# A change to a kernel

A Trainium2 kernel in raw Bass. Each change is traced through the code before it is run; then its result is given, and at the end why.

## The inputs

From the reference program:

~~~python
kernel_name = 'mk_perceiver_d2_seqx_r2_3d34b5'
~~~

The reference program's inputs, by name, type and shape:

~~~text
x: float32 [8, 64, 512]
ctx_1024: float32 [8, 1601, 512]
L0_xattn_q_w: float32 [512, 512]
L0_xattn_q_b: float32 [512]
L0_xattn_k_w: float32 [512, 512]
L0_xattn_k_b: float32 [512]
L0_xattn_v_w: float32 [512, 512]
L0_xattn_v_b: float32 [512]
L0_xattn_o_w: float32 [512, 512]
L0_xattn_o_b: float32 [512]
L0_attn_Wq: float32 [512, 1024]
L0_attn_Wk: float32 [512, 1024]
L0_attn_Wv: float32 [512, 1024]
L0_attn_Wo: float32 [1024, 512]
L0_attn_bo: float32 [512]
L0_ffn_w_gate: float32 [1408, 512]
L0_ffn_w_up: float32 [1408, 512]
L0_ffn_w_down: float32 [512, 1408]
L1_xattn_Wq: float32 [512, 512]
L1_xattn_bq: float32 [512]
L1_xattn_Wk: float32 [512, 512]
L1_xattn_bk: float32 [512]
L1_xattn_Wv: float32 [512, 512]
L1_xattn_bv: float32 [512]
L1_xattn_Wo: float32 [512, 512]
L1_xattn_bo: float32 [512]
L1_xattn_rel_k_table: float32 [65, 32]
L1_xattn_rel_v_table: float32 [65, 32]
L1_attn_ln1_g: float32 [512]
L1_attn_ln1_b: float32 [512]
L1_attn_ln2_g: float32 [512]
L1_attn_ln2_b: float32 [512]
L1_attn_time_decay: float32 [512]
L1_attn_time_first: float32 [512]
L1_attn_time_mix_k: float32 [512]
L1_attn_time_mix_v: float32 [512]
L1_attn_time_mix_r: float32 [512]
L1_attn_att_Wk: float32 [512, 512]
L1_attn_att_Wv: float32 [512, 512]
L1_attn_att_Wr: float32 [512, 512]
L1_attn_att_Wo: float32 [512, 512]
L1_attn_cm_k: float32 [512]
L1_attn_cm_r: float32 [512]
L1_attn_ffn_Wk: float32 [2048, 512]
L1_attn_ffn_Wr: float32 [512, 512]
L1_attn_ffn_Wv: float32 [512, 2048]
L1_ffn_Win: float32 [512, 64]
L1_ffn_bin_: float32 [64]
L1_ffn_W1: float32 [64, 16]
L1_ffn_b1: float32 [64, 16]
L1_ffn_W2: float32 [64, 16]
L1_ffn_b2: float32 [64]
L1_ffn_Wout: float32 [64, 512]
L1_ffn_bout: float32 [512]
~~~

## The kernel

This version passes the check below. Parts that the changes do not touch are left out, as marked.

~~~python
from contextlib import ExitStack
import numpy as np
import concourse.bass as bass
from concourse import mybir
from concourse.alu_op_type import AluOpType as ALU
ACT = mybir.ActivationFunctionType
AX = mybir.AxisListType
F32 = mybir.dt.float32
F32R = mybir.dt.float32r
U32 = mybir.dt.uint32
P = 128
B, SQ, D = 8, 64, 512
SK = 1601
TOK = B * SQ
NT = TOK // P
KC = D // P
NH = 16
# ... lines 18 to 40 left out
    def tensor(self, name, shape, dt=F32):
        t = self.nc.alloc_sbuf_tensor_at(name, shape, dt, offset=self.at)
        self.placed[name] = (self.at, shape)
        self.at += -(-4 * int(np.prod(shape[1:])) // 32) * 32
        return t
# ... lines 46 to 79 left out
    def tensor(self, pe, t, bank, src, ident):
        pe.wait_ge(self.tile_ready, t + 1)
        for c in range(KC):
            last = self.nc.tensor.transpose(bank[:, c * P:(c + 1) * P], src[:, t, c * P:(c + 1) * P], ident)
        last.then_inc(self.transposed, 1)
# ... lines 85 to 87 left out
def linear_to_tokens(nc, bank, xt, t, w, n0, n1, chunks=KC):
    for c in range(chunks):
        last = nc.tensor.matmul(bank[:, 0:n1 - n0], xt[:, c, t * P:(t + 1) * P], w[:, c, n0:n1],
                                start=(c == 0), stop=(c == chunks - 1))
    return last
def linear_to_features(nc, bank, w, g, xt, chunks=KC):
    for c in range(chunks):
        last = nc.tensor.matmul(bank, w[:, c, g * P:(g + 1) * P], xt[:, c, :], start=(c == 0), stop=(c == chunks - 1))
    return last
class Queries:
    def __init__(self, nc, s, turned, ready):
        self.nc, self.s, self.turned, self.ready = nc, s, turned, ready
    def scalar(self, act, t):
        act.wait_ge(self.turned, t + 1)
        for h in range(4):
            rows = slice(32 * h, 32 * h + 32)
            for b in range(2):
                self.nc.scalar.copy(self.s.BQ[rows, h // 2:HP:2, 2 * t + b, (h % 2) * SQ:(h % 2 + 1) * SQ],
                                    self.s.bank(4 + t)[rows, :].rearrange("p (g b q) -> p g b q", g=KC, b=2)[:, :, b, :]).then_inc(self.ready, 1)
    def tensor(self, pe, t):
        pe.wait_ge(self.ready, 8 * (t + 1))
def local_projections(nc, sem, s):
    with ExitStack() as ctx:
# ... lines 111 to 125 left out
        S = {n: sem("b1_" + n) for n in "x_hi x_lo k_hi k_lo v_hi v_lo q_hi q_lo xt_hi xt_lo".split()}
# ... lines 127 to 132 left out
        bank = s.bank
# ... lines 134 to 142 left out
        queries = Queries(nc, s, qt_ps, sem("bq0_in"))
        block = ctx.enter_context(nc.Block())
        @block.sync
        def _(sp):
            sp.dma_start(kvx[:], s.dram["ctx64"]).then_inc(l_ctx, 16)
            sp.dma_start(w0k[:], s.dram["w0k"]).then_inc(l_wk, 16)
            sp.dma_start(s.X[:], s.dram["x"]).then_inc(l_x, 16)
# ... lines 150 to 153 left out
            sp.dma_start(s.mask[:], s.dram["mask"]).then_inc(l_const, 16)
# ... lines 155 to 159 left out
        def _(pe):
# ... lines 161 to 174 left out
            def project(dst, x_hi, x_lo, n, t):
                return split_product(nc, dst, ((lambda c: x_hi[:, c, tile(t)], lambda c: x_lo[:, c, tile(t)]),
                                               (lambda c: hi[n][:, c, :], lambda c: lo[n][:, c, :])))
            pe.wait_ge(S["v_lo"], KC)
            for t in range(NT):
                project(bank(4 + t), hi["x"], lo["x"], "v", t).then_inc(kv_ps, 1)
# ... lines 181 to 185 left out
            for t in range(NT):
                pe.wait_ge(S["xt_lo"], t + 1)
                pe.wait_ge(kv_out, NT + t + 1)
                project(bank(4 + t), xt_hi, s.xt_lo, "q", t).then_inc(q_ps, 1)
# ... lines 190 to 192 left out
                for g in range(KC):
                    last = nc.tensor.transpose(bank(t)[:, g * P:(g + 1) * P], rk[:, t, g * P:(g + 1) * P], s.ident[:])
                last.then_inc(kt_ps, 1)
            for t in range(NT):
                pe.wait_ge(q_roped, t + 1)
                for g in range(KC):
                    last = nc.tensor.transpose(bank(4 + t)[:, g * P:(g + 1) * P], rq[:, t, g * P:(g + 1) * P], s.ident[:])
                last.then_inc(qt_ps, 1)
        @block.scalar
        def _(act):
            for n, loaded in (("x", l_ctx), ("k", l_wk), ("v", l_wv), ("q", l_wq)):
                act.wait_ge(loaded, 16)
                for c in range(KC):
                    nc.scalar.copy(hi[n][:, c], whole[n][:, c]).then_inc(S[n + "_hi"], 1)
            for t in range(NT):
                act.wait_ge(nm.transposed, t + 1)
                nc.scalar.copy(xt_hi[:, :, t * P:(t + 1) * P], bank(t).rearrange("p (c n) -> p c n", c=KC)).then_inc(S["xt_hi"], 1)
            for t in range(NT):
                act.wait_ge(kt_ps, t + 1)
                nc.scalar.copy(s.KT[:, 0:KC, t * P:(t + 1) * P],
                               bank(t).rearrange("p (g n) -> p g n", g=KC)).then_inc(kq_in, 1)
            act.wait_ge(bq_zero, 1)
            queries.scalar(act, 0)
        @block.gpsimd
        def _(pool):
            ch = Chain(pool, pl)
            ch.link(nc.gpsimd.memset(s.half[:], -0.5))
            nc.gpsimd.memset(s.BQ[:], 0.0).then_inc(bq_zero, 1)
            for t in range(NT):
                nm.pool(pool, t)
            pool.wait_ge(l_const, 16 * 7)
            for t in range(NT):
                pool.wait_ge(kv_out, t + 1)
                rotate(nc.gpsimd, ch, yk, rk, tk, t).then_inc(k_roped, 1)
                pool.wait_ge(k_roped, t + 1)
        @block.vector
        def _(dve):
            ch = Chain(dve, dv)
            def rest(n):
                for c in range(KC):
                    dve.wait_ge(S[n + "_hi"], c + 1)
                    nc.vector.tensor_tensor(lo[n][:, c], whole[n][:, c], hi[n][:, c].bitcast(F32), ALU.subtract).then_inc(S[n + "_lo"], 1)
            rest("x"), rest("k")
            dve.wait_ge(l_x, 16)
            nm.vector(dve, ch, s.X, s.XN)
            rest("v")
            dve.wait_ge(l_kb, 16)
            for t in range(NT):
                dve.wait_ge(kv_ps, t + 1)
                nc.vector.tensor_tensor(yk[:, t, :], bank(t), s.bias["kb"][:], ALU.add).then_inc(kv_out, 1)
            rest("q")
            dve.wait_ge(l_const, 16 * 7)
            for t in range(NT):
                dve.wait_ge(kv_ps, NT + t + 1)
                nc.vector.tensor_tensor(s.V[:, t, 0:D], bank(4 + t), s.bias["vb"][:], ALU.add).then_inc(kv_out, 1)
            for t in range(NT):
                dve.wait_ge(S["xt_hi"], t + 1)
                nc.vector.tensor_tensor(s.xt_lo[:, :, t * P:(t + 1) * P], bank(t).rearrange("p (c n) -> p c n", c=KC),
                                        xt_hi[:, :, t * P:(t + 1) * P].bitcast(F32), ALU.subtract).then_inc(S["xt_lo"], 1)
            for t in range(NT):
                dve.wait_ge(q_ps, t + 1)
                nc.vector.tensor_tensor(yq[:, t, :], bank(4 + t), s.bias["qb"][:], ALU.add).then_inc(q_out, 1)
                dve.wait_ge(q_out, t + 1)
                rotate(nc.vector, ch, yq, rq, tq, t).then_inc(q_roped, 1)
                dve.wait_ge(q_roped, t + 1)
    return queries
def small_attention(nc, sem, s, name, dh, scale, mask, w_out, out_bias, prefetch, at, nm, pt_at=None, beside=None, queries=None):
    with ExitStack() as ctx:
        m = Region(nc, at)
        sb = lambda n, shape: m.tensor(name + n, shape)
        per = P // dh
        groups = NH // per
        pairs_in_group = per // 2
        sc = s.XN[:].rearrange("p a n -> p (a n)").rearrange("p (t b h k) -> p t b h k", t=2, b=2, h=HP)
        pr = s.XT[:].rearrange("p a n -> p (a n)").rearrange("p (t h b k) -> p t h b k", t=2, h=HP, b=2)
        pT = (Region(nc, pt_at) if pt_at else m).tensor(name + "pT", [P, 2, HP, P])
        oT = sb("oT", [P, groups, TOK])
        mx, sm = sb("mx", [P, 2, 2, HP]), sb("sm", [P, 2, 2, HP])
        assert m.at <= nc.sbuf_usable_end
        s_ps, s_free, shifted, exped, p_ready = (sem(name + n) for n in ("s_ps", "s_free", "shifted", "exped", "p_ready"))
# ... lines 273 to 278 stand in the diff
            for n, dst, src in prefetch:
                sp.dma_start(dst, src).then_inc(s.loaded[n], 16)
        @block.tensor
        def _(pe):
# ... lines 283 to 293 stand in the diff
            def values(t):
# ... lines 295 to 302 stand in the diff
                pe.wait_ge(pt_out, t + 1)
                if t >= 1:
                    pe.wait_ge(o_out, t)
                for b in range(2):
                    for h in range(NH):
                        g, r = h // per, h % per * dh
                        last = nc.tensor.matmul(bank(4 + b)[r:r + dh, g * SQ:(g + 1) * SQ],
                                                s.V[b * SQ:(b + 1) * SQ, t, h * dh:(h + 1) * dh],
                                                pT[b * SQ:(b + 1) * SQ, t % 2, h // 2, h % 2 * SQ:(h % 2 + 1) * SQ],
                                                start=True, stop=True)
# ... lines 313 to 349 stand in the diff
                    dve.wait_ge(s_free, t + 1)
                    both = sc[:, t % 2]
                ch.link(nc.vector.tensor_reduce(mx[:, t % 2], both, AX.X, ALU.max))
                last = nc.vector.tensor_tensor(sc[:, t % 2], both, mx[:, t % 2].unsqueeze(3).broadcast_to([P, 2, HP, SQ]),
                                               ALU.subtract)
                last.then_inc(shifted, 1)
            def weigh(t):
                dve.wait_ge(exped, t + 1)
                ch.link(nc.vector.tensor_reduce(sm[:, t % 2], sc[:, t % 2], AX.X, ALU.add))
                ch.link(nc.vector.reciprocal(sm[:, t % 2], sm[:, t % 2]))
                if t >= 2:
                    dve.wait_ge(pt_ps, t - 1)
                nc.vector.tensor_tensor(pr[:, t % 2].rearrange("p h b k -> p b h k"), sc[:, t % 2],
                                        sm[:, t % 2].unsqueeze(3).broadcast_to([P, 2, HP, SQ]),
                                        ALU.mult).then_inc(p_ready, 1)
# ... lines 365 to 383 stand in the diff
            residual(NT - 1)
            nm.apply(dve, NT - 1, s.X, s.XN)
        @block.scalar
        def _(act):
            def exponentials(t):
                act.wait_ge(shifted, t + 1)
                nc.scalar.activation(sc[:, t % 2], sc[:, t % 2], ACT.Exp, scale=scale).then_inc(exped, 1)
            if queries:
                for t in range(1, NT):
                    queries.scalar(act, t)
            exponentials(0)
            for t in range(NT):
                if t + 1 < NT:
                    exponentials(t + 1)
                act.wait_ge(pt_ps, t + 1)
# ... lines 399 to 405 stand in the diff
                if beside:
                    beside.scalar(act, 2)
        @block.gpsimd
        def _(pool):
            for t in range(NT):
                nc.gpsimd.tensor_tensor(s.X[:, t, :], s.X[:, t, :], s.bias[out_bias][:], ALU.add).then_inc(xb_ready, 1)
            for t in range(NT):
                nm.pool(pool, t)
def split_product(nc, bank, parts, chunks=KC):
    (w_hi, w_lo), (x_hi, x_lo) = parts
    k = 0
    for w, x in ((w_hi, x_hi), (w_lo, x_hi), (w_hi, x_lo)):
        for c in range(chunks):
            last = nc.tensor.matmul(bank, w(c), x(c), start=(k == 0), stop=(k == 3 * chunks - 1))
            k += 1
    return last
GATE_GROUPS = ((0, 4), (4, 8), (8, IC))
GATE_ROWS = 4
WU_AHEAD = 5
class GateRounding:
    GRIDS = 4
    def __init__(self, nc, sem, s):
        self.nc, self.s, self.wg = nc, s, s.w["wg"]
        self.grids = Region(nc, s.xn_at).tensor("gate_grid", [P, self.GRIDS, D])
        self.loaded = [sem(f"gate_loaded{g}") for g in range(len(GATE_GROUPS))]
        self.divided, self.sized, self.added, self.rounded = (
            sem("gate_" + n) for n in ("divided", "sized", "added", "rounded"))
    def scale_of(self, r):
        return self.s.gate_scale[:, r].unsqueeze(2).broadcast_to([P, D // BLOCK, BLOCK])
    def load(self, sp):
        for g, (a, b) in enumerate(GATE_GROUPS):
            sp.dma_start(self.wg[:, a:b], self.s.dram["wg"][:, a:b]).then_inc(self.loaded[g], 16)
    def scales_of(self, dve, ch, g):
        v, (a, b) = self.nc.vector, GATE_GROUPS[g]
        dve.wait_ge(self.loaded[g], 16)
        for r in range(a, b):
            ch.add(v.tensor_reduce(self.s.gate_scale[:, r], blocks(self.wg[:, r]), AX.X, ALU.max, apply_absolute_value=True))
        ch.sync()
        sc, inv = self.s.gate_scale[:, a:b], self.s.gate_inverse[:, 0:b - a]
        ch.link(v.tensor_scalar(sc, sc, float(np.float32(1 / 6)), 1e-12, ALU.mult, ALU.max))
        ch.link(v.reciprocal(inv, sc))
        ch.link(v.tensor_scalar(inv, inv, -(1.0 - 2.0 ** -23), None, ALU.mult))
    def divide(self, dve, *rows):
        for r in rows:
            a = next(a for a, b in GATE_GROUPS if a <= r < b)
            inv = self.s.gate_inverse[:, r - a].unsqueeze(2).broadcast_to([P, D // BLOCK, BLOCK])
            self.nc.vector.tensor_tensor(blocks(self.wg[:, r]), blocks(self.wg[:, r]), inv, ALU.mult).then_inc(self.divided, 1)
    def size(self, act, r):
        act.wait_ge(self.divided, r + 1)
        if r >= self.GRIDS:
            act.wait_ge(self.rounded, r - self.GRIDS + 1)
        self.nc.scalar.activation(self.grids[:, r % self.GRIDS], self.wg[:, r], ACT.Abs, scale=WeightRounding.GRID).then_inc(self.sized, 1)
    def add(self, dve, *rows):
        for r in rows:
            q, grid = self.wg[:, r], self.grids[:, r % self.GRIDS]
            dve.wait_ge(self.sized, r + 1)
            self.nc.vector.scalar_tensor_tensor(q, grid, WeightRounding.GRID, q, ALU.max, ALU.add).then_inc(self.added, 1)
    def subtract(self, dve, *rows):
        for r in rows:
            q, grid = self.wg[:, r], self.grids[:, r % self.GRIDS]
            dve.wait_ge(self.added, r + 1)
            self.nc.vector.scalar_tensor_tensor(q, grid, WeightRounding.GRID, q, ALU.max, ALU.subtract).then_inc(self.rounded, 1)
    def join(self, dve, *rows):
        for r in rows:
            dve.wait_ge(self.rounded, r + 1)
            self.nc.vector.tensor_tensor(blocks(self.wg[:, r]), blocks(self.wg[:, r]), self.scale_of(r), ALU.mult)
def self_projections(nc, sem, s, nm):
    with ExitStack() as ctx:
        bq_zero = sem("bq1_zero")
        names = "k_ps k_out q_ps q_out v_ps v_out xt_hi xt_lo k_hi k_lo q_hi q_lo v_hi v_lo dve_step"
        S = {n: sem("b3_" + n) for n in names.split()}
        bank = s.bank
        m = Region(nc, s.tail)
        wk_hi, wq_hi = m.tensor("w1k_hi", [P, KC, 2 * D], F32R), m.tensor("w1q_hi", [P, KC, 2 * D], F32R)
        wv_hi = wk_hi
        xt_hi = Region(nc, s.bias_at).tensor("xt1_hi", [P, KC, TOK], F32R)
        xt_lo = s.xt_lo
        whole = {n: s.w["w1" + n] for n in "kqv"}
        hi = {"k": wk_hi, "q": wq_hi, "v": wv_hi}
        lo = {n: s.kept.rounded("w1" + n) for n in "kqv"}
# ... lines 486 to 500 left out
        def _(pool):
            nc.gpsimd.memset(s.BQ[:], 0.0).then_inc(bq_zero, 1)
# ... lines 503 to 523 left out
        def _(act):
# ... lines 525 to 542 left out
            for g in range(HP):
                rounded("v", g)
                act.wait_ge(S["q_ps"], g + 1)
                for h in range(2):
                    rows = slice(64 * h, 64 * h + 64)
                    nc.scalar.copy(s.BQ[rows, g, :, h * SQ:(h + 1) * SQ],
# ... lines 549 to 596 left out
class Fp4:
# ... lines 598 to 607 left out
    def divide(self, dve, ch, n, x):
# ... lines 609 to 611 left out
        ch.link(v.tensor_reduce(sc, x, AX.X, ALU.max, apply_absolute_value=True))
# ... lines 613 to 634 left out
class WeightRounding:
# ... lines 636 to 652 left out
    def vector(self, dve, ch, count):
        v = self.nc.vector
        for n in range(self.started, min(self.started + count, self.CHUNKS), 2):
# ... lines 656 to 660 left out
            for k in range(2):
                ch.add(v.tensor_reduce(self.scale_of(n + k), self.chunk(n + k), AX.X, ALU.max, apply_absolute_value=True))
# ... lines 663 to 697 left out
def fp4_layer(nc, sem, s, nm, after):
# ... lines 699 to 711 left out
    values = Region(nc, s.after_base)
    s.wv_hi, s.wv_lo = values.tensor("wv_hi", [P, KC, D], F32R), values.tensor("wv_lo", [P, KC, D], F32R)
    s.wv_end = values.at
# ... lines 715 to 727 left out
    g_ps, u_ps, silu_done, h_done, y_ps, x_done = (sem("b5_" + n) for n in ("g_ps", "u_ps", "silu", "h_done", "y_ps", "x_done"))
    bank = s.bank
# ... lines 730 to 742 left out
    groups = [([w[:, r, c * P:(c + 1) * P] for c in range(KC)], wT[:, :, r * P:(r + 1) * P])
              for w, wT in ((wg, wgT), (wu, wuT)) for r in range(IC)]
    WEIGHTS = len(groups)
    ends = []
    for name, j, _ in chunks:
        if name == "x":
            groups.append(([s.XN[:, j, c * P:(c + 1) * P] for c in range(KC)], s.XT[:, :, j * P:(j + 1) * P]))
        else:
            w, wT = (wd, wdT) if name == "d" else (h, hT)
            groups += [([w[:, j, c * P:(c + 1) * P] for c in range(c0, min(c0 + 4, IC))],
                        wT[:, c0:min(c0 + 4, IC), j * P:(j + 1) * P]) for c0 in range(0, IC, 4)]
        ends.append(len(groups))
# ... lines 755 to 763 left out
    with nc.Block() as block:
# ... lines 765 to 776 left out
        def _(dve):
            ch = Chain(dve, dv)
            def divide(n):
# ... lines 780 to 782 left out
                elif name == "d":
# ... lines 784 to 800 left out
            def residual(t):
                dve.wait_ge(y_ps, t + 1)
                nc.vector.tensor_tensor(s.X[:, t, :], s.X[:, t, :], bank(6 + t % 2), ALU.add).then_inc(x_done, 1)
                dve.wait_ge(x_done, t + 1)
                after.moments(ch, t, s.X)
            whole(X0)
            for k in by_vector:
                to = groups[k][1]
# ... lines 809 to 813 left out
            divide(H0 + 2), product(10), complete(H0 + 2), product(11), divide(H0 + 3), residual(0), complete(H0 + 3), residual(1)
            after.apply(dve, 0, s.X, s.XN)
# ... lines 816 to 818 left out
            residual(2)
            after.apply(dve, 1, s.X, s.XN)
            dve.wait_ge(s.l_wkv, 32)
            dve.wait_ge(turned, len(groups))
            nc.vector.tensor_copy(s.wv_hi[:], s.raw_wv[:]).then_inc(v_hi, 1)
            after.apply(dve, 2, s.X, s.XN)
            dve.wait_ge(v_hi, 1)
            nc.vector.tensor_tensor(s.wv_lo[:], s.raw_wv[:], s.wv_hi[:].bitcast(F32), ALU.subtract).then_inc(v_lo, 1)
            residual(3)
            after.apply(dve, 3, s.X, s.XN)
# ... lines 829 to 833 left out
        def _(act):
            def empty(ks):
                for k in ks:
                    to = groups[k][1]
# ... lines 838 to 858 left out
        def _(pe):
# ... lines 860 to 864 left out
            def turn(ks):
                for k in ks:
                    if k >= 2:
                        wait_copied(pe, k - 2)
                    for c, src in enumerate(groups[k][0]):
# ... lines 870 to 872 left out
            for kind, k in ORDER:
# ... lines 874 to 876 left out
                elif kind == "gu":
# ... lines 878 to 883 left out
                    linear_to_tokens(nc, bank(2 + k % 2), s.XT, t, wgT, a, b).then_inc(g_ps, 1)
                    linear_to_tokens(nc, bank(4 + k % 2), s.XT, t, wuT, a, b).then_inc(u_ps, 1)
                elif kind == "down":
                    pe.wait_ge(turned_out, copied_by_scalar(ends[H0 + k]))
                    if k >= 2:
                        pe.wait_ge(x_done, k - 1)
                    linear_to_tokens(nc, bank(6 + k % 2), hT, k, wdT, 0, D, IC).then_inc(y_ps, 1)
            pe.wait_ge(turned_out, copied_by_scalar(len(groups)))
# ... lines 892 to 980 left out
def cross_attention(nc, sem, s, nm, after, after2):
    rel_scr = nc.dram_tensor("rel_scr", [B, PAIRS, P, SKEW], F32, kind="Internal").ap()
    p_scr = nc.dram_tensor("p_scr", [PAIRS, P, SKEW], F32, kind="Internal").ap()
    bank = s.bank
# ... lines 985 to 1018 left out
    names = ("l_small zeroed p_zeroed one_set q_ps q_out k_hi k_lo dve_step bias_ready relk_ready "
             "split_hi split_lo k_ps v_ps k_out_act k_out_dve v_out rel_ps rel_out_act rel_out_dve "
             "s_ps corrected s_out peaked exped t_ps et_out pv_done r_ps r_out inverted normed e_stored near_loaded "
             "biased y_ps added").split()
    S = {n: sem("x_" + n) for n in names}
# ... lines 1024 to 1029 left out
    def wait_copied(eng, unit):
        if unit[0] == "v":
            eng.wait_ge(S["v_out"], V_NTH[unit])
        elif on_dve(unit):
# ... lines 1034 to 1042 left out
    def wait_k_free(eng, b, c):
        if c == NCH - 1:
            eng.wait_ge(S["s_ps"], len(S_JOBS) * b + 4)
        elif b >= 1:
# ... lines 1047 to 1077 left out
    with nc.Block() as block:
# ... lines 1079 to 1118 left out
        def _(pool):
# ... lines 1120 to 1133 left out
            for t in range(NT):
                nc.gpsimd.tensor_tensor(s.X[:, t, :], s.X[:, t, :], s.b3o[:], ALU.add).then_inc(S["biased"], 1)
# ... lines 1136 to 1139 left out
        def _(pe):
# ... lines 1141 to 1184 left out
            def scores(b, job):
                c, o = S_JOBS[job]
                n = keys_of_chunk(c)[1]
                if o == 0:
                    for g in range(KC):
                        wait_copied(pe, ("k", (b * NCH + c), b, c, g))
                if b == 0 and job == 0:
                    pe.wait_ge(S["rel_out_act"], 2 * B)
                    pe.wait_ge(S["rel_out_dve"], 2 * B)
                else:
                    pe.wait_ge(S["s_out"], 4 * (b * len(S_JOBS) + job))
                for gg in range(2):
                    for r in range(4):
                        rows = slice(32 * r, 32 * r + 32)
                        last = nc.tensor.matmul(bank(r)[64 * gg:64 * gg + 64, 0:n], qT[rows, 2 * o + gg, b * SQ:(b + 1) * SQ],
                                                K[c][rows, 2 * o + gg, 0:n], start=True, stop=True)
                last.then_inc(S["s_ps"], 1)
# ... lines 1202 to 1222 left out
            def weigh(b, kt):
                pe.wait_ge(S["et_out"], T_GROUPS * b + 2 * kt + 2)
                if kt == 0:
                    pe.wait_ge(S["normed"], b)
                end = kt == KT_TILES
                if not end:
                    pe.wait_ge(S["v_out"], b * KT_TILES + kt + 1)
                n = EDGE if end else keys_of_tile(kt)[1]
                for o in range(OCT):
                    for gg in range(2):
                        for r in range(4):
                            g = 2 * o + gg
                            h = 4 * g + r
                            value = relv[:, 0:DH] if end else V[0:n, (b * KT_TILES + kt) % V_RING, h * DH:(h + 1) * DH]
                            last = nc.tensor.matmul(bank(BANK_O)[32 * r:32 * r + 32, g * SQ:(g + 1) * SQ], value,
                                                    ET[0:n, (2 * kt + o) % ET_RING, r * P + gg * SQ:r * P + (gg + 1) * SQ],
                                                    start=(kt == 0 and g == 0), stop=end, skip_group_check=True)
                last.then_inc(S["pv_done"], 1)
# ... lines 1241 to 1251 left out
            def output(t):
# ... lines 1253 to 1257 left out
                linear_to_tokens(nc, bank(2 + t % 2), s.YT, t, s.w3o, 0, D).then_inc(S["y_ps"], 1)
            for p, ba, items in PERIODS:
                for kind, k in items:
# ... lines 1261 to 1264 left out
                    elif kind == "s":
                        scores(p, k)
                    elif kind == "t":
                        turn(ba, k)
                    elif kind == "p":
                        weigh(ba, k)
                    elif kind == "r":
                        spread_inverse(ba, k)
                    elif kind == "o":
                        output(k)
        @block.scalar
        def _(act):
# ... lines 1277 to 1320 left out
            for p, ba, items in PERIODS:
                for kind, k in items:
# ... lines 1323 to 1328 left out
                    elif kind == "t":
                        turned(ba, k)
                    elif kind == "s" and k == len(S_JOBS) - 1:
                        exponentials(p)
                    elif kind == "r":
                        inverse_copy(ba, k)
        @block.vector
        def _(dve):
# ... lines 1337 to 1375 left out
            def score_copies(b, job):
# ... lines 1377 to 1381 left out
                if c == 0:
                    dve.wait_ge(corr_loaded, 16 * PAIRS * (b + 1))
                    dve.wait_ge(S["e_stored"], 32 * b)
                    first = s.PS[:, 0:4, 0:EDGE]
# ... lines 1386 to 1397 left out
                if job == len(S_JOBS) - 1:
                    dve.wait_ge(S["s_out"], 4 * (b + 1) * len(S_JOBS))
                    ch.link(v.tensor_reduce(peak[:], tops[:], AX.X, ALU.max))
# ... lines 1401 to 1411 left out
            def add_output(t):
                dve.wait_ge(S["biased"], t + 1)
                dve.wait_ge(S["y_ps"], t + 1)
                v.tensor_tensor(s.X[:, t, :], s.X[:, t, :], bank(2 + t % 2), ALU.add).then_inc(S["added"], 1)
            def norms(t):
                dve.wait_ge(S["added"], t + 1)
                after.moments(ch, t, s.X)
                dve.wait_ge(S["v_ps"], len(V_NTH))
                after.apply(dve, t, s.X, s.x0)
# ... lines 1421 to 1423 left out
            for p, ba, items in PERIODS:
                for kind, k in items:
                    if kind == "u" and k % 2:
# ... lines 1427 to 1429 left out
                        elif on_dve(unit):
# ... lines 1431 to 1433 left out
                    elif kind == "s":
                        score_copies(p, k)
                    elif kind == "t" and k == 6:
                        invert(ba)
                    elif kind == "o":
                        add_output(k)
                    elif kind == "l":
                        norms(k)
                    elif kind == "norm":
# ... lines 1443 to 1455 left out
def cross_output(nc, sem, s, nm, nm2):
    last = NT - 1
    dv = sem("b8_dve_step")
    y_ps, x_done = (sem("b8_" + n) for n in ("y_ps", "x_done"))
    out = s.bank(4)
    with nc.Block() as block:
# ... lines 1462 to 1465 left out
        def _(pe):
            linear_to_tokens(nc, out, s.YT, last, s.w3o, 0, D).then_inc(y_ps, 1)
# ... lines 1468 to 1472 left out
        def _(dve):
            ch = Chain(dve, dv)
            dve.wait_ge(y_ps, 1)
            nc.vector.tensor_tensor(s.X[:, last, :], s.X[:, last, :], out, ALU.add).then_inc(x_done, 1)
            dve.wait_ge(x_done, 1)
            nm.moments(ch, last, s.X)
            nm.apply(dve, last, s.X, s.x0)
# ... lines 1480 to 1490 left out
    def tensor(self, pe, nm):
        s = self.s
        pe.wait_ge(nm.tile_ready, NT)
        for c in range(KC):
            for t in range(NT):
                last = self.nc.tensor.transpose(s.bank(c)[:, t * P:(t + 1) * P], s.XN[:, t, c * P:(c + 1) * P], s.ident[:])
            last.then_inc(self.turned, 1)
# ... lines 1498 to 1514 left out
def time_mix(nc, sem, s, nm, after):
# ... lines 1516 to 1532 left out
    names = ("mixed k_ps v_ps r_ps k_in v_in gate_in pads dve_step decay_exp biases top_done rectified "
             "exps num_pool den_part num_part den_ps num_ps inverted gated y_ps x_done").split()
    S = {n: sem("b9_" + n) for n in names}
    bank = s.bank
    row = lambda ap: ap.rearrange("p b q -> p (b q)")
    with nc.Block() as block:
        @block.tensor
        def _(pe):
# ... lines 1541 to 1580 left out
            for c in range(KC):
                pe.wait_ge(S["gated"], c + 1)
                for t in range(NT):
                    last = nc.tensor.matmul(bank(t), gate[:, c].rearrange("p b q -> p (b q)")[:, t * P:(t + 1) * P], w["awo"][:, c, :],
                                            start=(c == 0), stop=(c == KC - 1))
                    if c == KC - 1:
                        last.then_inc(S["y_ps"], 1)
# ... lines 1588 to 1625 left out
        def _(dve):
# ... lines 1627 to 1662 left out
            for t in range(NT):
                dve.wait_ge(S["y_ps"], t + 1)
                v.tensor_tensor(s.x0[:, t, :], s.x0[:, t, :], bank(t), ALU.add).then_inc(S["x_done"], 1)
                dve.wait_ge(S["x_done"], t + 1)
# ... lines 1667 to 1670 left out
def channel_mix(nc, sem, s, nm, after):
# ... lines 1672 to 1696 left out
    S = {n: sem("b10_" + n) for n in ("l_v mixed k_hi k_lo x_hi x_lo h_ps relu squared h_hi h_lo one v_split r_ps gate_in kv_ps "
                                      "x_sum x_done dve_step u_ps unit inner acc biased o_ps out_done stored").split()}
    bank = s.bank
    flat = lambda x: x.rearrange("p c b q -> p c (b q)")
    AHEAD = 4
    with nc.Block() as block:
        @block.sync
        def _(sp):
# ... lines 1705 to 1708 left out
            for t in range(NT):
                sp.wait_ge(S["out_done"], t + 1)
                sp.dma_start(s.out[:, t, :], s.X[:, t, :]).then_inc(S["stored"], 16)
            sp.wait_ge(S["stored"], 16 * NT)
        @block.gpsimd
        def _(pool):
# ... lines 1715 to 1722 left out
            for t in range(NT):
                nc.gpsimd.tensor_tensor(s.X[:, t, :], s.X[:, t, :], s.x0[:, t, :], ALU.add).then_inc(S["x_sum"], 1)
            pool.wait_ge(s.loaded["kan"], 64)
            for t in range(NT):
                after.pool(pool, t)
                pool.wait_ge(after.tile_ready, t + 1)
                nc.gpsimd.tensor_tensor(s.X[:, t, :], s.X[:, t, :], bout[:], ALU.add).then_inc(S["biased"], 1)
# ... lines 1730 to 1828 left out
        def _(dve):
# ... lines 1830 to 1852 left out
            def residual(t):
                out = flat(y[:])[:, t]
                dve.wait_ge(S["kv_ps"], t + 1)
                dve.wait_ge(S["gate_in"], t + 1)
                dve.wait_ge(S["x_sum"], t + 1)
                ch.link(v.tensor_tensor(out, bank(4 + t), gate[:, t, :], ALU.mult))
                v.tensor_tensor(s.X[:, t, :], s.X[:, t, :], out, ALU.add).then_inc(S["x_done"], 1)
                dve.wait_ge(S["x_done"], t + 1)
                after.moments(ch, t, s.X)
                after.apply(dve, t, s.X, s.XN)
# ... lines 1863 to 1872 left out
            def add_output(t):
                dve.wait_ge(S["biased"], t + 1)
                dve.wait_ge(S["o_ps"], t + 1)
                v.tensor_tensor(s.X[:, t, :], s.X[:, t, :], bank(t), ALU.add).then_inc(S["out_done"], 1)
            residual(0), inner_sum(0), residual(1), add_output(0), inner_sum(1), residual(2), add_output(1), residual(3)
# ... lines 1878 to 1880 left out
def perceiver_kernel(nc, dram, out):
    s = Shared()
    s.dram, s.out = dram, out
    with ExitStack() as kept:
        sem = lambda name: kept.enter_context(nc.semaphore(name))
        s.PS = kept.enter_context(nc.psum_tensor("PS", [P, 8, D], F32))
        s.bank = lambda i: s.PS[:, i, :]
        m = Region(nc, nc.sbuf_base)
        s.X = m.tensor("X", [P, NT, D])
# ... lines 1890 to 1906 left out
        s.mask = m.tensor("mask", [P, SQ])
        s.KT, s.V = m.tensor("KT", [P, HP, TOK]), m.tensor("V", [P, NT, 2 * D])
        s.BQ = m.tensor("BQ", [P, HP, B, P])
# ... lines 1910 to 1920 left out
        with nc.cleanup_on_exit():
            queries = local_projections(nc, step, s)
            small_attention(nc, step, s, "a0_", 32, 32 ** -0.5, True, "w0o", "ob", [(n, s.w[n][:], dram[n]) for n in ("w1k", "w1q", "w1v")],
                            s.tail, n1, queries=queries)
# ... lines 1925 to 1937 left out
def layouts(i):
# ... lines 1939 to 1943 left out
    a = {
# ... lines 1945 to 1948 left out
        "mask": np.where(np.arange(SQ)[None, :] <= q[:, None], 0.0, -1e30).astype(np.float32),
# ... lines 1950 to 1999 left out
~~~

## The check

Each version is built for the chip and then run in the instruction-level simulator with its race detector on. The run must end, and the outputs must be finite and agree with the reference within bounds. A version can fail by a data race, a semaphore race, a deadlock, NaN or inf, wrong values, a read of memory that it has not written, or a refusal by the build. The simulator fills memory that was never written with NaN and refuses most reads of bytes that still belong to an earlier tile.

## Change 1, to the kernel above

~~~diff
--- before.py
+++ after.py
@@ -273,6 +273,8 @@
         pt_ps, pt_out, o_ps, o_out, y_ps, x_done = (sem(name + n) for n in ("pt_ps", "pt_out", "o_ps", "o_out", "y_ps", "x_done"))
         xb_ready, dv = sem(name + "xb_ready"), sem(name + "dve_step")
         bank = s.bank
+        score_bank = lambda t: 2 * (t % 2)
+        y_bank = lambda t: t
         block = ctx.enter_context(nc.Block())
         @block.sync
         def _(sp):
@@ -283,11 +285,11 @@
             def scores(t):
                 if queries:
                     queries.tensor(pe, t)
-                if t >= 1:
-                    pe.wait_ge(s_free if mask else shifted, t)
+                if t >= 2:
+                    pe.wait_ge(s_free if mask else shifted, t - 1)
                 for b in range(2):
                     for hp in range(HP):
-                        last = nc.tensor.matmul(bank(b)[:, hp * SQ:(hp + 1) * SQ], s.BQ[:, hp, 2 * t + b, :],
+                        last = nc.tensor.matmul(bank(score_bank(t) + b)[:, hp * SQ:(hp + 1) * SQ], s.BQ[:, hp, 2 * t + b, :],
                                                 s.KT[:, hp // pairs_in_group, (2 * t + b) * SQ:(2 * t + b + 1) * SQ],
                                                 start=True, stop=True)
                 last.then_inc(s_ps, 1)
@@ -295,8 +297,10 @@
                 pe.wait_ge(p_ready, t + 1)
                 if t >= 1:
                     pe.wait_ge(pt_out, t)
+                elif queries:
+                    queries.tensor(pe, NT - 1)
                 for hp in range(HP):
-                    last = nc.tensor.transpose(bank(2 + hp // 4)[:, hp % 4 * P:(hp % 4 + 1) * P],
+                    last = nc.tensor.transpose(bank(6 + hp // 4)[:, hp % 4 * P:(hp % 4 + 1) * P],
                                                pr[:, t % 2, hp, :, :].rearrange("p b k -> p (b k)"), s.ident[:])
                 last.then_inc(pt_ps, 1)
             def context(t):
@@ -313,37 +317,25 @@
                 last.then_inc(o_ps, 1)
             def project(t):
                 pe.wait_ge(o_out, t + 1)
-                if t >= 2:
-                    pe.wait_ge(x_done, t - 1)
-                linear_to_tokens(nc, bank(6 + t % 2), oT, t, s.w[w_out], 0, D, groups).then_inc(y_ps, 1)
+                pe.wait_ge(s_free if mask else shifted, 3 + t // 2)
+                linear_to_tokens(nc, bank(y_bank(t)), oT, t, s.w[w_out], 0, D, groups).then_inc(y_ps, 1)
             pe.wait_ge(s.loaded[w_out], 16)
-            if mask:
-                scores(0), scores(1), values(0), scores(2), context(0), values(1), scores(3), context(1)
-                values(2), project(0), context(2), values(3), project(1), context(3), project(2), project(3)
-            else:
-                scores(0)
-                for t in range(NT):
-                    if t + 1 < NT:
-                        scores(t + 1)
-                    if t >= 1:
-                        project(t - 1)
-                    values(t)
-                    context(t)
-                project(NT - 1)
+            scores(0), scores(1), values(0), scores(2), context(0), values(1), scores(3), context(1), project(0)
+            values(2), context(2), project(1), values(3), project(2), context(3), project(3)
         @block.vector
         def _(dve):
             ch = Chain(dve, dv)
             def residual(t):
                 dve.wait_ge(xb_ready, NT)
                 dve.wait_ge(y_ps, t + 1)
-                nc.vector.tensor_tensor(s.X[:, t, :], bank(6 + t % 2), s.X[:, t, :], ALU.add).then_inc(x_done, 1)
+                nc.vector.tensor_tensor(s.X[:, t, :], bank(y_bank(t)), s.X[:, t, :], ALU.add).then_inc(x_done, 1)
                 dve.wait_ge(x_done, t + 1)
                 nm.moments(ch, t, s.X)
             def soften(t):
                 if t >= 2:
                     dve.wait_ge(exped, t - 1)
                 dve.wait_ge(s_ps, t + 1)
-                both = s.PS[:, 0:2, :].rearrange("p b (h k) -> p b h k", k=SQ)
+                both = s.PS[:, score_bank(t):score_bank(t) + 2, :].rearrange("p b (h k) -> p b h k", k=SQ)
                 if mask:
                     m = s.mask[:].unsqueeze(1).unsqueeze(1).broadcast_to([P, 2, HP, SQ])
                     nc.vector.tensor_tensor(sc[:, t % 2], both, m, ALU.add).then_inc(s_free, 1)
@@ -365,19 +357,11 @@
             def other(count):
                 if beside:
                     beside.vector(dve, ch, count)
-            soften(0)
-            for t in range(NT):
-                weigh(t)
-                if t + 1 < NT:
-                    soften(t + 1)
-                other(2)
-                if t >= 1 and not mask:
-                    residual(t - 1)
+            soften(0), soften(1), weigh(0), other(2), soften(2), weigh(1), other(2), soften(3), weigh(2), other(2)
+            residual(0), weigh(3), other(2), residual(1)
             if beside:
                 beside.finish(dve, ch)
-            if mask:
-                for t in range(NT - 1):
-                    residual(t)
+            residual(2)
             dve.wait_ge(p_ready, NT)
             for t in range(NT - 1):
                 nm.apply(dve, t, s.X, s.XN)
@@ -399,7 +383,7 @@
                 if t >= 2:
                     act.wait_ge(o_ps, t - 1)
                 nc.scalar.copy(pT[:, t % 2].rearrange("p h n -> p (h n)"),
-                               s.PS[:, 2:4, :].rearrange("p b n -> p (b n)")).then_inc(pt_out, 1)
+                               s.PS[:, 6:8, :].rearrange("p b n -> p (b n)")).then_inc(pt_out, 1)
                 act.wait_ge(o_ps, t + 1)
                 nc.scalar.copy(oT[:, :, t * P:(t + 1) * P].rearrange("p g (b q) -> p b g q", b=2),
                                s.PS[:, 4:6, 0:groups * SQ].rearrange("p b (g q) -> p b g q", q=SQ)).then_inc(o_out, 1)
~~~

### Trace

1. The hunks, in order.
   - Hunk 1 adds `score_bank = lambda t: 2 * (t % 2)` and `y_bank = lambda t: t`.
   - Hunk 2: `scores(t)` writes banks 0,1 (even t) or 2,3 (odd t), and its wait loosens from count t at t>=1 to count t-1 at t>=2.
   - Hunk 3: `values(t)` moves from banks 2,3 to 6,7, and `values(0)` gains `queries.tensor(pe, NT - 1)`.
   - Hunk 4: `project(t)` moves from bank 6+t%2 to bank t. It loses the `x_done` wait and gains a wait for `3 + t // 2`. One PE order serves both attentions. `residual` and `soften` read the new banks.
   - Hunk 5 gives one DVE order for both attentions.
   - Hunk 6: the Scalar copy into `pT` reads banks 6:8.

2. Score banks. `scores(2)` overwrites banks 0,1 after `s_free`/`shifted` >= 1, and `scores(3)` overwrites banks 2,3 after >= 2. Does count 1 mean that the last reader of tile 0 is done? With the mask, the only PSUM reader is the add `nc.vector.tensor_tensor(sc[:, t % 2], both, m, ALU.add).then_inc(s_free, 1)`. Without it, `tensor_reduce` and then the subtract read `both`, and `last.then_inc(shifted, 1)` sits on the subtract, behind the linked reduce. Count 1 therefore releases banks 0,1 and count 2 releases banks 2,3.

3. Project banks. Project 0 and 1 wait for 3+0 = 3, so `soften(2)` has left banks 0,1. Project 2 and 3 wait for 4, so `soften(3)` has left banks 2,3. No scores tile is issued later: `scores(3)` precedes `project(0)`. Is the removed `x_done` wait still needed? It guarded reuse of bank 6+t%2. Each of the four projections now owns its bank, so nothing is reused. `residual(t)` waits `y_ps` >= t+1 and reads the same `bank(y_bank(t))`. While it reads bank 0, `project(1)` writes bank 1, and different banks do not collide.

4. Banks 4 to 7 at the start of the masked attention. `queries.scalar(act, t)` copies from `bank(4 + t)`, with t = 1..3 running inside this block. `values(0)` now writes banks 6,7. Could it overwrite query tiles 2 and 3 before they are copied? `queries.tensor(pe, 3)` waits `ready` >= 32. The copies raise it by 4 rows groups × 2 = 8 per tile, 32 in all, every one from Scalar. So all four banks are read first. `context(0)` into banks 4,5 follows on the same PE queue. The Scalar copies wait only for `turned`, so no cycle arises here.

5. Banks 2,3 are now written early, by `scores(1)`. Their earlier readers in the masked case are the `s.KT` copies on Scalar, which stand before `queries.scalar(act, 0)` in that queue. `scores(1)` waits `ready` >= 16, and ScalarE is strict FIFO per the Trainium skill's PSUM page, so those copies come before. In the second attention `queries` is absent and even `scores(0)` reads `s.BQ` and `s.KT` with no wait, which works only if the `nc.Block()` boundary joins the engines. The same join covers banks 2,3, but its code is not printed.

6. `values`/`pT`/`context`. The transposes fill banks 6 and 7 (`6 + hp // 4`), and the copy reads `s.PS[:, 6:8, :]`, which matches. Reuse by `values(t)` waits `pt_out` >= t. `context(t)` reuses banks 4,5 after `o_out` >= t. `pT[t % 2]` at t=2 waits `o_ps` >= 1, and at t=3 `o_ps` >= 2. None of these bank pairs meets banks 0..3.

7. SBUF reuse in the new DVE order. `soften(2)` rewrites `sc[0]`, which `weigh(0)` has just read; with the mask its add now follows `weigh(0)` directly. What orders the two? `soften(2)` waits `s_ps` >= 3. `scores(2)` follows `values(0)` in PE order, and that waits `p_ready` >= 1, the increment on the very multiply that reads `sc[0]`. `soften(3)` has the same chain through `values(1)` and `p_ready` 2. Scalar's in-place exponential is covered by `exped` >= t-1. `pr[0]` in `weigh(2)` waits `pt_ps` >= 1, and in `weigh(3)` `pr[1]` waits 2. `mx` and `sm` alternate with linked instructions between uses.

8. Deadlock walk.
   - PE: `scores(0)`, `scores(1)`, then `values(0)` needs `weigh(0)`, which needs `exped` 1 and so `shifted` 1. That resolves.
   - `scores(2)` needs count 1, and `context(0)` needs `pt_out` 1 from Scalar's t=0 trip, after `exponentials(1)` with `shifted` 2. `soften(1)` precedes `weigh(0)`, so it is there.
   - `values(1)` needs `weigh(1)`, behind `soften(2)`, which needs `s_ps` 3, already issued.
   - `scores(3)` needs count 2. `context(1)` needs Scalar's t=1 trip, after `exponentials(2)` (`shifted` 3).
   - `project(0)` needs `o_out` 1 and count 3, both reached.
   - `values(2)` needs `weigh(2)` behind `soften(3)`, which needs `s_ps` 4: issued. `context(2)` needs `pt_out` 3, after `shifted` 4.
   - `project(1)` needs `o_out` 2. DVE's `residual(0)` needs `y_ps` 1, already issued, so `weigh(3)` runs and `values(3)` gets `p_ready` 4.
   - `project(2)` needs `o_out` 3. `context(3)` and `project(3)` follow. `residual(1)` and `residual(2)` need `y_ps` 2 and 3.
   
   The walk ends without a cycle.

9. `beside` in the unmasked case. Its inner waits are partly left out. Suppose the strictest case, where `other` number k needs Scalar's `beside.scalar` of trip k-1. Trip 0 needs `o_ps` 1, so `context(0)`, whose needs precede the first `other`. Trip 1 needs `weigh(1)` and `soften(2)`, both before the second. Trip 2 needs `soften(3)` and `weigh(2)`, both before the third, with `project(0)` free of DVE residuals. Trip 3 needs `weigh(3)`, before the fourth, and `project(2)`, whose waits are met by then. Even that reading clears; there are still four calls of 2.

10. Residuals moved earlier under the mask. `residual(0)` runs before `weigh(3)`, while `sc` still lives in `s.XN` and `pr` in `s.XT`. `nm.moments(ch, t, s.X)` names only `s.X`; its body is left out. The replaced unmasked schedule already called residuals between weighs. The writer of `s.XN` is `nm.apply`, still behind `dve.wait_ge(p_ready, NT)` and, in queue order, every weigh. `xb_ready` >= NT protects `s.X`.

11. Operand rules. The residual add has one PSUM input and one SBUF input, within the rule that VectorE takes at most one tensor from PSUM, as the Trainium skill's PSUM page says. The score matmuls fill 8×64 = 512 fp32, one bank each. `project` accumulates as one group alone in its bank, beginning with `start=(c == 0)`, so no other open group loses its bits. Bank indices reach at most 7.

12. Weighing. No fault was found. The riskiest new access is `values(0)` writing banks 6,7 over the query transposes; `elif queries: queries.tensor(pe, NT - 1)` closes it. Next is project's reuse of score banks, closed by the wait for `3 + t // 2`. What stays open is left-out code: the norm's `moments` and the block join. The forecast is that the version passes.

Verdict before the run: it passes the check (chance of passing: 92 in 100).

### Result

The version passed the check. It also gave the right result on a Trainium2 chip.

## Why change 1 passed

A near version failed with a data race:

~~~text
PsumBankConflict: PSUM bank conflict (core 0): PE WRITE(PS) and the earlier Activation READ(PS) both use PSUM bank 6, partitions 0-31, and nothing orders them: the earlier instruction is Activation instruction #42 and engine PE is only synchronized with Activation instructions through #40.
Prior Instruction I-963 : ACT TensorCopy out=[dt.float32@BQ_70_set+640:[[8192, 32], [2048, 4], [1, 64]]] in=[dt.float32@PS_set+3136:[[4096, 32], [128, 4], [1, 64]]]  update:S[bq0_in]++1
[cut]
~~~

From that version to this one:

~~~diff
--- before.py
+++ after.py
@@ -274,6 +274,6 @@
         xb_ready, dv = sem(name + "xb_ready"), sem(name + "dve_step")
         bank = s.bank
-        score_bank = lambda t: 6 * (t % 2)
-        y_bank = lambda t: score_bank(t // 2) + t % 2
+        score_bank = lambda t: 2 * (t % 2)
+        y_bank = lambda t: t
         block = ctx.enter_context(nc.Block())
         @block.sync
@@ -298,6 +298,8 @@
                 if t >= 1:
                     pe.wait_ge(pt_out, t)
+                elif queries:
+                    queries.tensor(pe, NT - 1)
                 for hp in range(HP):
-                    last = nc.tensor.transpose(bank(2 + hp // 4)[:, hp % 4 * P:(hp % 4 + 1) * P],
+                    last = nc.tensor.transpose(bank(6 + hp // 4)[:, hp % 4 * P:(hp % 4 + 1) * P],
                                                pr[:, t % 2, hp, :, :].rearrange("p b k -> p (b k)"), s.ident[:])
                 last.then_inc(pt_ps, 1)
@@ -382,5 +384,5 @@
                     act.wait_ge(o_ps, t - 1)
                 nc.scalar.copy(pT[:, t % 2].rearrange("p h n -> p (h n)"),
-                               s.PS[:, 2:4, :].rearrange("p b n -> p (b n)")).then_inc(pt_out, 1)
+                               s.PS[:, 6:8, :].rearrange("p b n -> p (b n)")).then_inc(pt_out, 1)
                 act.wait_ge(o_ps, t + 1)
                 nc.scalar.copy(oT[:, :, t * P:(t + 1) * P].rearrange("p g (b q) -> p b g q", b=2),
~~~

The weakest place is PSUM banks 6 and 7, which still hold query tiles 2 and 3 while `queries.scalar(act, t)` copies them out of `bank(4 + t)` inside the attention block. The rule, from the message and the Trainium skill's PSUM page, is that two engines need an order before using one bank and quadrant.

The near version had `score_bank = lambda t: 6 * (t % 2)`, so `scores(1)` wrote banks 6 and 7 after waiting only `ready` >= 8 × 2 = 16, the copies of tiles 0 and 1. The message's read fits: `PS_set+3136` is 6 × 512 + 64, bank 6, and `BQ_70_set+640` is 5 × 128, so 2t + b = 5, tile 2 with b = 1. PE was ordered only "through #40", the read is #42. The message does not name the PE write; it is likely `scores(1)`.

Here odd scores go to banks 2 and 3. The first writer of bank 6 is `values(0)`, held by `queries.tensor(pe, NT - 1)`, `ready` >= 32, all copies. It also waits `p_ready` 1, reached through `exped` 1 from `exponentials(0)`, queued behind those copies on Scalar; so the added line is likely redundant (not run).

The trace in hindsight. Step 4 decided it: it asked who still reads banks 6 and 7 and counted 4 × 2 × 4 = 32. Step 5 is incomplete where it says "Their earlier readers in the masked case are the `s.KT` copies": banks 2 and 3 were also read by the `yk` add, the `xt_hi` copies and the `xt_lo` subtract; the `s.KT` copies are only the latest, so its close stands. The other counts hold on recount. Steps 5, 9 and 10 leaned on left-out code: the block join, the inner waits of `beside`, and `moments`. The pass in the simulator and the right result on the chip settle those doubts for this version.

To carry over. When a change moves PSUM bank assignments, list for each newly written bank the reads still running from the preceding phase, and check that the writer's wait count covers the tile held in that bank, not just the writer's own inputs.
